# Relative-position band product narrowed to its distinct columns, with the repeated column expanded during PSUM evacuation

A Trainium2 kernel in raw Bass, reviewed for correctness before it was run.

## The reference

~~~python
import numpy as np
import jax
import jax.numpy as jnp
def _softmax(x, axis=-1):
    return jax.nn.softmax(x, axis=axis)
def _gelu(x):
    return jax.nn.gelu(x, approximate=True)
def _silu(x):
    return jax.nn.silu(x)
def _sigmoid(x):
    return jax.nn.sigmoid(x)
def _layernorm(x, axis=-1, eps=1e-05):
    m = jnp.mean(x, axis=axis, keepdims=True)
    v = jnp.var(x, axis=axis, keepdims=True)
    return (x - m) / jnp.sqrt(v + eps)
def _scatter_add(tgt, idx, src, axis=0):
    return tgt.at[idx].add(src)
def _segment_sum(src, seg, n):
    return jax.ops.segment_sum(src, seg, n)
kernel_name = 'mk_seq_postln_d1_jaxref_r4_c38f5d'
def setup_inputs(seed: int=0):
    np.random.seed(seed)
    _w = jnp.asarray
    def _L0_attn_setup():
        import jax, jax.numpy as jnp
        import numpy as np
        import math
        B, L, E, H, K = (4, 256, 256, 16, 64)
        D = E // H
        def _attend(q, in_proj_weight, in_proj_bias, out_w, out_b, rel_pe):
            b, l, e = q.shape
            h, d = (H, D)
            qkv = q @ in_proj_weight.T + in_proj_bias
            qh, kh, vh = jnp.split(qkv, 3, axis=-1)
            qh = qh.reshape(b, l, h, d).transpose(0, 2, 1, 3)
            kh = kh.reshape(b, l, h, d).transpose(0, 2, 1, 3)
            vh = vh.reshape(b, l, h, d).transpose(0, 2, 1, 3)
            qh = qh / math.sqrt(d)
            scores = jnp.einsum('bhid,bhjd->bhij', qh, kh)
            pos = jnp.arange(l)
            rel = jnp.clip(pos[None, :] - pos[:, None], -K, K) + K
            bias_r = jnp.einsum('bhid,rd->bhir', qh, rel_pe)
            bias = jnp.take_along_axis(bias_r, jnp.broadcast_to(rel[None, None], (b, h, l, l)), axis=-1)
            attn = jax.nn.softmax(scores + bias, axis=-1)
            out = jnp.einsum('bhij,bhjd->bhid', attn, vh)
            out = out.transpose(0, 2, 1, 3).reshape(b, l, e)
            return out @ out_w.T + out_b
        key = jax.random.key(seed)
        ks = jax.random.split(key, 4)
        s = 1.0 / math.sqrt(E)
        return {'q': jax.random.normal(ks[0], (B, L, E), dtype=jnp.float32), 'in_proj_weight': jax.random.normal(ks[1], (3 * E, E), dtype=jnp.float32) * s, 'in_proj_bias': jnp.zeros((3 * E,), dtype=jnp.float32), 'out_w': jax.random.normal(ks[2], (E, E), dtype=jnp.float32) * s, 'out_b': jnp.zeros((E,), dtype=jnp.float32), 'rel_pe': jax.random.normal(ks[3], (2 * K + 1, D), dtype=jnp.float32) * (1.0 / math.sqrt(D))}
    _L0_attn_in = _L0_attn_setup()
    def _L0_ffn_setup():
        import jax, jax.numpy as jnp
        import numpy as np
        def _binarize(w):
            alpha = jax.lax.stop_gradient(jnp.mean(jnp.abs(w), axis=1, keepdims=True))
            bw = alpha * jnp.sign(w)
            return w + jax.lax.stop_gradient(bw - w)
        key = jax.random.key(seed)
        k1, k2, k3, k4, k5 = jax.random.split(key, 5)
        D, H = (256, 1024)
        x = jax.random.normal(k1, (64, 196, D), dtype=jnp.float32)
        w1 = jax.random.normal(k2, (H, D), dtype=jnp.float32) * 0.02
        b1 = jax.random.normal(k3, (H,), dtype=jnp.float32) * 0.02
        w2 = jax.random.normal(k4, (D, H), dtype=jnp.float32) * 0.02
        b2 = jax.random.normal(k5, (D,), dtype=jnp.float32) * 0.02
        return {'x': x, 'w1': w1, 'b1': b1, 'w2': w2, 'b2': b2}
    _L0_ffn_in = _L0_ffn_setup()
    _d = {'L0_attn_q': _L0_attn_in['q'], 'L0_attn_in_proj_weight': _L0_attn_in['in_proj_weight'], 'L0_attn_in_proj_bias': _L0_attn_in['in_proj_bias'], 'L0_attn_out_w': _L0_attn_in['out_w'], 'L0_attn_out_b': _L0_attn_in['out_b'], 'L0_attn_rel_pe': _L0_attn_in['rel_pe'], 'L0_ffn_w1': _L0_ffn_in['w1'], 'L0_ffn_b1': _L0_ffn_in['b1'], 'L0_ffn_w2': _L0_ffn_in['w2'], 'L0_ffn_b2': _L0_ffn_in['b2']}
    _x0 = _d['L0_attn_q']
    _d['L0_attn_q'] = jax.random.normal(jax.random.fold_in(jax.random.key(seed), 1), (8, 1024, 256), dtype=_x0.dtype)
    del _x0
    return _d
def reference(L0_attn_q, L0_attn_in_proj_weight, L0_attn_in_proj_bias, L0_attn_out_w, L0_attn_out_b, L0_attn_rel_pe, L0_ffn_w1, L0_ffn_b1, L0_ffn_w2, L0_ffn_b2):
    def _L0_attn_ref(q, in_proj_weight, in_proj_bias, out_w, out_b, rel_pe):
        import jax, jax.numpy as jnp
        import numpy as np
        import math
        B, L, E, H, K = (4, 256, 256, 16, 64)
        D = E // H
        def _attend(q, in_proj_weight, in_proj_bias, out_w, out_b, rel_pe):
            b, l, e = q.shape
            h, d = (H, D)
            qkv = q @ in_proj_weight.T + in_proj_bias
            qh, kh, vh = jnp.split(qkv, 3, axis=-1)
            qh = qh.reshape(b, l, h, d).transpose(0, 2, 1, 3)
            kh = kh.reshape(b, l, h, d).transpose(0, 2, 1, 3)
            vh = vh.reshape(b, l, h, d).transpose(0, 2, 1, 3)
            qh = qh / math.sqrt(d)
            scores = jnp.einsum('bhid,bhjd->bhij', qh, kh)
            pos = jnp.arange(l)
            rel = jnp.clip(pos[None, :] - pos[:, None], -K, K) + K
            bias_r = jnp.einsum('bhid,rd->bhir', qh, rel_pe)
            bias = jnp.take_along_axis(bias_r, jnp.broadcast_to(rel[None, None], (b, h, l, l)), axis=-1)
            attn = jax.nn.softmax(scores + bias, axis=-1)
            out = jnp.einsum('bhij,bhjd->bhid', attn, vh)
            out = out.transpose(0, 2, 1, 3).reshape(b, l, e)
            return out @ out_w.T + out_b
        return _attend(q, in_proj_weight, in_proj_bias, out_w, out_b, rel_pe)
    def _L0_ffn_ref(x, w1, b1, w2, b2):
        import jax, jax.numpy as jnp
        import numpy as np
        def _binarize(w):
            alpha = jax.lax.stop_gradient(jnp.mean(jnp.abs(w), axis=1, keepdims=True))
            bw = alpha * jnp.sign(w)
            return w + jax.lax.stop_gradient(bw - w)
        bw1 = _binarize(w1)
        h = jnp.einsum('bsd,hd->bsh', x, bw1) + b1
        h = jax.nn.gelu(h, approximate=False)
        bw2 = _binarize(w2)
        out = jnp.einsum('bsh,dh->bsd', h, bw2) + b2
        return out
    x = L0_attn_q
    x = _layernorm(x + _L0_attn_ref(x, L0_attn_in_proj_weight, L0_attn_in_proj_bias, L0_attn_out_w, L0_attn_out_b, L0_attn_rel_pe), axis=-1)
    x = _layernorm(x + _L0_ffn_ref(x, L0_ffn_w1, L0_ffn_b1, L0_ffn_w2, L0_ffn_b2), axis=-1)
    return x
_drawn_inputs = setup_inputs
def setup_inputs(seed=0):
    import zlib
    import numpy as np
    out = dict(_drawn_inputs(seed))
    spreads = {'L0_attn_in_proj_bias': (0.0, 0.1), 'L0_attn_out_b': (0.0, 0.1)}
    factors = {'L0_attn_rel_pe': 5.861, 'L0_ffn_b1': 8.0, 'L0_ffn_b2': 2.923}
    for name, (base, spread) in spreads.items():
        noise = np.random.default_rng([zlib.crc32(name.encode()), seed]).standard_normal(out[name].shape)
        drawn = base * np.exp(spread * noise) if base else spread * noise
        out[name] = jnp.asarray(drawn.astype(out[name].dtype))
    for name, factor in factors.items():
        out[name] = (out[name] * factor).astype(out[name].dtype)
    return out
~~~

## The kernel before

This version passed the check below.

Parts that the change does not touch are left out, as marked.

~~~python
from contextlib import ExitStack
import concourse.bass as bass
from concourse import mybir
F32 = mybir.dt.float32
BF16 = mybir.dt.bfloat16
ALU = mybir.AluOpType
ACT = mybir.ActivationFunctionType
AX_X = mybir.AxisListType.X
P = 128
TERM_Q = (0, 0, 1, 0, 2, 1)
TERM_K = (0, 1, 0, 2, 0, 1)
TERMS = len(TERM_Q)
PARTS = 3
LOWEST = -3.0e38
def flat(ap, offset, dims):
    return bass.AP(tensor=ap.tensor, offset=ap.offset + offset, ap=[list(d) for d in dims])
def over(ap, count, at):
    dims = [list(d) for d in ap.ap]
    return bass.AP(tensor=ap.tensor, offset=ap.offset, ap=dims[:at] + [[0, count]] + dims[at:])
def post_ln_block(nc, x, w_in, b_in, w_out, b_out, rel, w1, b1, w2, b2, out):
    B, T, E = x.shape
    R, D = rel.shape
    H = E // D
    HID = w1.shape[0]
    REACH = R // 2
    NT = T // P
    HG = 4
    NG = H // HG
    G = B * NG
    KE = E // P
    KH = HID // P
    PAD = 32
    HALF = REACH
    ROWS = TERMS * D
    QROWS = ROWS + 2
    EPS = 1e-5
    assert R == P + 1 and D * HG * 2 == P and KE == 2 and T % 512 == 0
    outer = ExitStack()
    with outer:
        def sem_in(ctx, name):
            return ctx.enter_context(nc.semaphore(name))
        def sb_in(ctx, name, shape, dt):
            return ctx.enter_context(nc.sbuf_tensor(name, shape, dt))
        split_scr = nc.dram_tensor("split_scr", [3, PARTS, G, HG * D, T], BF16).ap()
        v_scr = nc.dram_tensor("v_scr", [G, P, NT, HG * PAD], F32).ap()
        BAND_ROW = 3 * P
        band_scr = nc.dram_tensor("band_scr", [2 * HG * NT * P + 1, BAND_ROW], F32).ap()
        o_scr = nc.dram_tensor("o_scr", [B, H, D + 1, T], F32).ap()
        inverse_scr = nc.dram_tensor("inverse_scr", [B * T // 512, H, 512], F32).ap()
# ... lines 50 to 60 left out
        with ExitStack() as ctx:
# ... lines 62 to 74 left out
            bank = [ctx.enter_context(nc.psum_tensor(f"bank{i}", [P, 512], F32)) for i in range(8)]
            with ExitStack() as c0:
# ... lines 77 to 133 left out
                def _(act):
                    def evacuate(n):
                        src, dst = jobs[n]
                        act.wait_ge(s_tr, n + 1)
                        nc.scalar.activation(dst, bank[n % 8][:, 0:len(src) * P], ACT.Copy).then_inc(s_eva, 1)
                    act.dma_start(b_col[:], b_in[0:2 * E].rearrange("(j p) -> p j", p=P),
                                  allow_slow_non_contiguous=True).then_inc(s_small, 16)
# ... lines 141 to 173 left out
                def _(dve):
# ... lines 175 to 205 left out
                    for j in range(2):
                        nc.vector.tensor_copy(alpha2_wide[:, j, :], over(alpha2[:, j], P, 1)).then_inc(s_src, 1)
                    for n in range(9, len(jobs), 2):
                        evacuate(n)
                    for j in range(KH):
                        nc.vector.tensor_tensor_reduce(out=junk1[:, j, :], in0=w1_s[:, j, :], in1=sgn1[:, j, :],
                                                       scale=1.0 / E, scalar=0.0, op0=ALU.mult, op1=ALU.add,
                                                       accum_out=alpha1[:, j:j + 1])
                @block.tensor
                def _(pe):
                    pe.wait_ge(s_set, 4)
                    pe.wait_ge(s_win, 16)
                    for n, (src, dst) in enumerate(jobs):
# ... lines 219 to 224 left out
                        if n >= 8:
                            pe.wait_ge(s_evd if n % 2 else s_eva, (n - 8) // 2 + 1)
                        for j, a in enumerate(src):
                            last = nc.tensor.transpose(bank[n % 8][:, j * P:(j + 1) * P], a, ident[:])
                        last.then_inc(s_tr, 1)
            WHOLES = 6
# ... lines 231 to 235 left out
            PRODUCTS = 12
            token = sb("token", [P, 4], F32)
            K_CHUNKS = [(w, m, half) for m in range(2) for half in range(2) for w in (1, 2)]
            Q_CHUNKS = [(0, m, half) for m in range(2) for half in range(2)]
            CHUNKS = len(K_CHUNKS) + len(Q_CHUNKS)
            V_AFTER = (6, 7, 8, 9)
            STORES = 3 * PARTS + NG
# ... lines 243 to 277 left out
            def _(sp):
# ... lines 279 to 305 left out
                sp.wait_ge(s_zero, 16 * (2 * HG + 1))
            @block.tensor
            def _(pe):
                with pe.Fori(0, B // 2) as i:
                    for a in range(2):
                        b = i * 2 + a
                        job = 0
                        def free_bank():
# ... lines 314 to 317 left out
                            elif job < 12:
                                pe.wait_ge(s_xev, b * 4 + (job - 7))
                            else:
                                pe.wait_ge(s_chunk, b * CHUNKS + (CHUNKS + 2 * (job - 11)))
                            return bank[job % 8]
                        pe.wait_ge(s_x[a], i * 16 + 16)
                        for half in range(2):
                            for kt in range(KE):
                                dst = free_bank()
                                for j in range(4):
                                    last = nc.tensor.transpose(dst[:, j * P:(j + 1) * P],
                                                               x_s[:, a, half * 4 + j, kt * P:(kt + 1) * P], ident[:])
                                last.then_inc(s_turned, 1)
                                job += 1
                        pe.wait_ge(s_xev, b * 4 + 4)
                        for what in (1, 2, 0):
                            if what == 2:
                                for n0 in range(0, NT, 2):
                                    dst = free_bank()
                                    for n in (n0, n0 + 1):
                                        for kt in range(KE):
                                            last = nc.tensor.matmul(dst[:, (n - n0) * E:(n - n0 + 1) * E],
                                                                    xT[:, a, kt, n * P:(n + 1) * P],
                                                                    wT[:, kt, 2 * E:3 * E],
# ... lines 342 to 344 left out
                                continue
                            shift = HALF if what == 0 else 0
                            for m in range(2):
                                for half in range(2):
                                    dst = free_bank()
                                    for kt in range(KE):
                                        c0 = shift + half * 512
                                        last = nc.tensor.matmul(dst[:, :],
                                                                wT[:, kt, what * E + m * P:what * E + (m + 1) * P],
                                                                xT[:, a, kt, c0:c0 + 512],
# ... lines 355 to 358 left out
            def _(act):
                with act.Fori(0, B // 2) as i:
                    for a in range(2):
                        b = i * 2 + a
                        job = 0
                        for half in range(2):
                            for kt in range(KE):
                                act.wait_ge(s_turned, b * 4 + (8 + job + 1))
                                if half == 1:
                                    nc.scalar.activation(xT[:, a, kt, 0:HALF], bank[job][:, 512 - HALF:512], ACT.Copy)
                                last = nc.scalar.activation(xT[:, a, kt, HALF + half * 512:HALF + (half + 1) * 512],
                                                            bank[job][:, :], ACT.Copy)
                                last.then_inc(s_xev, 1)
                                job += 1
                        act.wait_ge(s_store[a], i * 16 * STORES + 16 * STORES)
                        chunk = 0
                        for what in (1, 0):
                            job = (12, 4)[what]
                            for m in range(2):
                                for half in range(2):
                                    act.wait_ge(s_job, b * PRODUCTS + (job - 3))
                                    src = bank[job % 8]
                                    kinds = [(0, [(0, 512, bq_col, float(D) ** -0.5)])] if what == 0 else [
                                        (1, [(0, HALF, bk_right, 1.0), (HALF, 512, bk_left, 1.0)] if half == 0
                                         else [(0, 512, bk_left, 1.0)]),
                                        (2, [(0, 512, bk_right, 1.0)])]
                                    for w, pieces in kinds:
# ... lines 386 to 431 left out
        with ExitStack() as ctx:
# ... lines 433 to 436 left out
            KBUF = 3
            IP = NT // 2
            UNITS = IP * NT
            ITEMS = NT * HG
            CH = ITEMS // 2
            CHUNK_EVERY = UNITS // CH
            CHUNK_AT = 1
            CHUNKS_AHEAD = CH * 5 // 8
            PROLOGUE_CH = CH + CHUNKS_AHEAD
            PAIR_ITEMS = ITEMS // IP
            assert ITEMS == UNITS
            BAND_READS = [16 * HG // 2 * (2 if t == NT - 1 else 1) for t in range(NT)]
            UNROLL = 6
            LOOPS = (G - 2) // UNROLL
# ... lines 451 to 457 left out
            BANDS_OUT = 4
            assert CH % BANDS_OUT == 0
            band_out = sb("band_out", [P, BANDS_OUT, 2, 2 * P], F32)
            probs = sb("probs", [P, 2, HG, 2 * P], F32)
            partial_max = sb("partial_max", [P, 2, ITEMS], F32)
# ... lines 463 to 466 left out
            weigh_ps = [ctx.enter_context(nc.psum_tensor(f"weigh_ps{a}", [P, HG, 2 * P], F32)) for a in range(2)]
            look_ps = [ctx.enter_context(nc.psum_tensor(f"look_ps{a}", [P, 512], F32)) for a in range(2)]
            band_ps = ctx.enter_context(nc.psum_tensor("band_ps", [P, 2, 2 * P], F32))
            sum_ps = ctx.enter_context(nc.psum_tensor("sum_ps", [P, 2 * P], F32))
# ... lines 471 to 476 left out
            s_bp = sem("band_product_ready")
            s_be = sem("band_product_read")
            s_bw = [sem(f"band_written{a}") for a in range(BANDS_OUT)]
            s_b = [sem(f"band_in{t}") for t in range(NT)]
            s_look = [sem(f"look_ready{a}") for a in range(2)]
# ... lines 482 to 492 left out
            def key_kind(n, t):
                return 0 if n <= t + 1 else 1
            def look_pieces(t):
                pieces = []
                for pos in range(NT):
                    n = (t + pos) % NT
                    kind, half = key_kind(n, t), pos // 4
                    last = pieces[-1] if pieces else None
                    if last and last[0] == half and last[2] == kind and last[3] + last[4] == n:
                        last[4] += 1
                    else:
                        pieces.append([half, pos % 4 * P, kind, n, 1])
                return pieces
            def chunk_of(j):
                n = (j + CHUNKS_AHEAD) % CH
                ahead = 1 if j + CHUNKS_AHEAD < CH else 2
                return ahead, n // 2, 2 * (n % 2)
            def wait_apart(eng, *waits):
# ... lines 511 to 521 left out
            def _(sp):
                def load_queries(s, k, pair):
                    col = slice(pair * 2 * P, (pair + 1) * 2 * P)
                    for t in range(TERMS):
                        sp.dma_start(queries[t * D:(t + 1) * D, k % 2, pair],
                                     split_scr[0, TERM_Q[t], s].rearrange("(h d) t -> d h t", h=HG)[:, :, col]
                                     ).then_inc(s_q[k % 2][pair], 16)
                def write_band(s, j, k, tile, h0):
                    sp.wait_ge(s_be, s * CH + (j + 1))
                    a = j % BANDS_OUT
                    sp.dma_start(flat(band_scr, (((k % 2) * HG + h0) * NT + tile) * P * BAND_ROW + P,
                                      [[BAND_ROW, P], [NT * P * BAND_ROW, 2], [1, 2 * P]]),
                                 band_out[:, a]).then_inc(s_bw[a], 16)
                def read_band(s, j, k, tile, h0):
                    a = j % BANDS_OUT
                    written = s * (16 * CH // BANDS_OUT) + 16 * (j // BANDS_OUT + 1)
                    sp.wait_ge(s_bw[a], written)
                    base = (((k % 2) * HG + h0) * NT + tile) * P * BAND_ROW + P
                    def read(c0, c1, offset):
                        sp.dma_start(band[:, k % 2, tile, h0:h0 + 2, c0:c1],
                                     flat(band_scr, base + offset,
                                          [[BAND_ROW - 1, P], [NT * P * BAND_ROW, 2], [1, c1 - c0]])
# ... lines 544 to 546 left out
                    elif tile == NT - 1:
                        read(0, P, 0)
                        read(P, P + HALF, 2 * P)
                    else:
                        read(0, 2 * P, 0)
                def load_minus_max(s, k, pair):
# ... lines 553 to 564 left out
                def step(s, k, look=True, ahead=True):
                    def move_band(j, to_dram):
                        d, tile, h0 = chunk_of(j)
                        if look if d == 1 else ahead:
                            if to_dram:
                                write_band(s, PROLOGUE_CH + j, k + d, tile, h0)
                            else:
                                read_band(s, PROLOGUE_CH + j, k + d, tile, h0)
                    for u in range(1, UNITS + 1):
                        if u % NT == 0 and ahead:
# ... lines 575 to 580 left out
                        if u == UNITS:
                            move_band(CH - 1, to_dram=False)
                            store_sums(s, IP - 1)
                        if u == 3:
# ... lines 585 to 589 left out
                def read_prologue_band(j):
                    read_band(0, j, j // CH, j % CH // 2, 2 * (j % 2))
                load_queries(0, 0, 0)
                load_queries(0, 0, 1)
                for j in range(PROLOGUE_CH):
                    if j % 4 == 2 and j // 4 + 2 < 2 * IP:
                        load_queries((j // 4 + 2) // IP, (j // 4 + 2) // IP, (j // 4 + 2) % IP)
                    tile, h0 = j % CH // 2, 2 * (j % 2)
                    write_band(0, j, j // CH, tile, h0)
                    if j >= 2:
                        read_prologue_band(j - 2)
                for j in (PROLOGUE_CH - 2, PROLOGUE_CH - 1):
                    read_prologue_band(j)
                for pair in range(IP - 1):
                    load_minus_max(0, 0, pair)
                with sp.Fori(0, LOOPS) as i:
                    for k in range(UNROLL):
                        step(i * UNROLL + k, k)
                step(G - 2, G - 2, ahead=False)
                step(G - 1, G - 1, look=False, ahead=False)
                for pair in range(IP):
                    sp.wait_ge(s_ho[pair], 16 * HG * (G + 1))
            @block.gpsimd
            def _(pool):
                def load_values(s, k):
                    pool.dma_start(values[:, k % 2], v_scr[s]).then_inc(s_v[k % 2], 16)
                nc.gpsimd.memset(no_band, 0.0).then_inc(s_set, 1)
                pool.wait_ge(s_set, 1)
                for a in range(2):
                    nc.gpsimd.memset(band[:, a, 0, :, 0:HALF], 0.0).then_inc(s_set, 1)
                    nc.gpsimd.memset(band[:, a, NT - 1, :, P + HALF:2 * P], 0.0).then_inc(s_set, 1)
                load_values(0, 0)
                load_keys(pool, 1, 1, s_keys[1])
                pool.wait_ge(s_set, 5)
                for a in range(KBUF):
                    nc.gpsimd.memset(keys[ROWS:QROWS, a], 1.0).then_inc(s_set, 1)
                pool.wait_ge(s_set, 5 + KBUF)
                nc.gpsimd.memset(token[:, 0:1], 0.0).then_inc(s_ws, 1)
                for pair in range(IP):
                    nc.gpsimd.memset(token[:, pair + 1:pair + 2], 0.0).then_inc(s_ho[pair], 16 * HG)
                def step(s, k, ahead=True):
                    wait_apart(pool, (s_sc, s * UNITS + 1))
                    load_values(s + 1, k + 1)
                    if ahead:
                        load_keys(pool, s + 2, k + 2, s_keys[(k + 2) % KBUF])
                with pool.Fori(0, LOOPS) as i:
                    for k in range(UNROLL):
                        step(i * UNROLL + k, k)
                step(G - 2, G - 2, ahead=False)
            @block.scalar
            def _(act):
                def copy_band(s, j):
                    act.wait_ge(s_bp, s * CH + (j + 1))
                    if j >= BANDS_OUT:
                        act.wait_ge(s_bw[j % BANDS_OUT], s * (16 * CH // BANDS_OUT) + 16 * (j // BANDS_OUT))
                    nc.scalar.activation(band_out[:, j % BANDS_OUT], band_ps[:], ACT.Copy).then_inc(s_be, 1)
                def copy_sums(s, pair):
                    act.wait_ge(s_av, s * IP + (pair + 1))
                    act.wait_ge(s_ho[pair], s * (16 * HG) + 16 * HG)
                    nc.scalar.activation(weighted_s[:, pair], sum_ps[:], ACT.Copy).then_inc(s_ws, 1)
                def step(s, k, look=True, ahead=True):
                    for u in range(UNITS):
                        act.wait_ge(s_sc, s * UNITS + (u + 1))
                        nc.scalar.activation(probs[:, u % 2], weigh_ps[u % 2][:], ACT.Exp).then_inc(s_pr, 1)
                        if u and u % NT == 0:
                            copy_sums(s, u // NT - 1)
                        j = u // CHUNK_EVERY
                        if u % CHUNK_EVERY == CHUNK_AT and (look if chunk_of(j)[0] == 1 else ahead):
                            copy_band(s, PROLOGUE_CH + j)
                    copy_sums(s, IP - 1)
                for j in range(PROLOGUE_CH):
                    copy_band(0, j)
                    if j < TERMS:
                        load_keys(act, 0, 0, s_keys_first, [j])
                with act.Fori(0, LOOPS) as i:
                    for k in range(UNROLL):
                        step(i * UNROLL + k, k)
                step(G - 2, G - 2, ahead=False)
                step(G - 1, G - 1, look=False, ahead=False)
            @block.vector
            def _(dve):
                def look(s, k, item):
                    tile, h = item // HG, item % HG
                    count = s * ITEMS + (item + 1)
                    col = tile // 2 * PAIR_ITEMS + h * 2 + tile % 2
                    wait_apart(dve, (s_look[0], count), (s_b[tile], (s + 1) * BAND_READS[tile]))
                    mine = band[:, k % 2, tile, h]
                    bias = flat(mine, 0, [mine.ap[0], [no_band.offset - mine.offset, 2], [1, 2 * P]])
                    both = look_ps[0][:].rearrange("p (a c) -> p a c", a=2)
                    nc.vector.tensor_tensor_reduce(
                        out=both, in0=both, in1=bias, scale=1.0, scalar=LOWEST, op0=ALU.add, op1=ALU.max,
                        accum_out=partial_max[:, 0, col:col + 1]).then_inc(s_seen[0], 1)
                    dve.wait_ge(s_look[1], count)
                    nc.vector.reduce_max(partial_max[:, 1, col:col + 1], look_ps[1][:], AX_X).then_inc(s_seen[1], 1)
                def row_maxima(s, pair):
                    col = slice(pair * PAIR_ITEMS, (pair + 1) * PAIR_ITEMS)
                    dve.wait_ge(s_seen[1], s * ITEMS + (pair + 1) * PAIR_ITEMS)
                    nc.vector.tensor_reduce(row_max[:], partial_max[:, :, col].rearrange("p a i -> p i a"), AX_X,
                                            ALU.max).then_inc(s_rm, 1)
                def negate(s, pair):
                    count = s * IP + (pair + 1)
                    turned = look_ps[0][0:PAIR_ITEMS, 0:P]
                    dve.wait_ge(s_rmT, count)
                    nc.vector.tensor_scalar(minus_max[:, pair, 0, :], turned, -1.0, None, ALU.mult).then_inc(s_hi, 1)
                    dve.wait_ge(s_hi, count)
                    nc.vector.scalar_tensor_tensor(out=minus_max[:, pair, 1, :], in0=turned, scalar=-1.0,
                                                   in1=minus_max[:, pair, 0, :], op0=ALU.mult,
                                                   op1=ALU.subtract).then_inc(s_mm, 1)
                def looks(s, k, before=True):
                    for item in range(ITEMS):
                        pair = item // PAIR_ITEMS
                        if item % PAIR_ITEMS == 0 and item:
                            row_maxima(s, pair - 1)
                        look(s, k, item)
                        if item % PAIR_ITEMS == 0 and item:
                            negate(s, pair - 1)
                        if item == 0 and before:
                            negate(s - 1, IP - 1)
                def step(s, k):
                    row_maxima(s, IP - 1)
                    looks(s + 1, k + 1)
                dve.wait_ge(s_set, 5)
                looks(0, 0, before=False)
                with dve.Fori(0, LOOPS) as i:
                    for k in range(UNROLL):
                        step(i * UNROLL + k, k)
                step(G - 2, G - 2)
                row_maxima(G - 1, IP - 1)
                negate(G - 1, IP - 1)
            @block.tensor
            def _(pe):
                def query_tile(k, h, tile):
                    return queries[0:ROWS, k % 2, tile // 2, h, tile % 2 * P:(tile % 2 + 1) * P]
                def band_product(count, k, tile, h0, first=False):
                    if not first:
                        pe.wait_ge(s_be, count)
                    for h in range(2):
                        last = nc.tensor.matmul(band_ps[:, h], query_tile(k, h0 + h, tile),
                                                rel_terms[:, 0:2 * P] if tile < NT - 1 else
                                                rel_terms[:].rearrange("p (a c) -> p a c", a=3)[:, 0:3:2],
                                                start=True, stop=True)
                    last.then_inc(s_bp, 1)
                def look(s, k, item, half, first=False):
                    tile, h = item // HG, item % HG
                    if half == 0 and item % PAIR_ITEMS == 1 and not (first and item == 1):
                        pe.wait_ge(s_mm, s * IP + item // PAIR_ITEMS)
                    elif not (first and item == 0):
                        pe.wait_ge(s_seen[half], s * ITEMS + item)
                    for bank, col, kind, n, tiles in look_pieces(tile):
                        if bank == half:
                            last = nc.tensor.matmul(look_ps[half][:, col:col + tiles * P],
                                                    query_tile(k, h, tile),
                                                    keys[0:ROWS, k % KBUF, kind, h, n * P:(n + tiles) * P],
                                                    start=True, stop=True)
                    last.then_inc(s_look[half], 1)
                def turn_max(s, pair, looking=True):
                    pe.wait_ge(s_rm, s * IP + (pair + 1))
                    if looking:
                        pe.wait_ge(s_seen[0], s * ITEMS + ((pair + 1) * PAIR_ITEMS + 1))
                    nc.tensor.transpose(look_ps[0][0:PAIR_ITEMS, 0:P], row_max[:], ident[:]).then_inc(s_rmT, 1)
                def scores(s, k, u, heads=range(HG)):
                    pair, n = u // NT, u % NT
                    for h in heads:
                        dst = weigh_ps[u % 2][:, h]
                        started = False
                        for e in range(2):
                            tile = 2 * pair + e
                            side = (n - tile) % NT
                            if side < 2:
                                nc.tensor.matmul(dst[:, e * P:(e + 1) * P], band[:, k % 2, tile, h, side * P:(side + 1) * P], ident[:],
                                                 is_transpose=True, start=not started, stop=False,
                                                 skip_group_check=True)
                                started = True
                        kinds = [key_kind(n, 2 * pair + e) for e in range(2)]
                        spans = [(0, 2, kinds[0])] if kinds[0] == kinds[1] else [(0, 1, kinds[0]), (1, 2, kinds[1])]
                        for e0, e1, kind in spans:
                            last = nc.tensor.matmul(dst[:, e0 * P:e1 * P], keys[:, k % KBUF, kind, h, n * P:(n + 1) * P],
                                                    queries[:, k % 2, pair, h, e0 * P:e1 * P],
                                                    start=not started, stop=(e1 == 2), skip_group_check=True)
                            started = True
                    if h == HG - 1:
                        last.then_inc(s_sc, 1)
                def weighted(s, k, u):
                    pair, n = u // NT, u % NT
                    pe.wait_ge(s_pr, s * UNITS + (u + 1))
                    if n == 0:
                        pe.wait_ge(s_ws, s * IP + (pair + 1))
                    for h in range(HG):
                        last = nc.tensor.matmul(sum_ps[h * PAD:(h + 1) * PAD, :],
                                                values[:, k % 2, n, h * PAD:(h + 1) * PAD], probs[:, u % 2, h],
                                                start=(n == 0), stop=(n == NT - 1), tile_position=(0, h * PAD))
                    if n == NT - 1:
                        last.then_inc(s_av, 1)
                def step(s, k, look_on=True, ahead=True):
                    pe.wait_ge(s_v[k % 2], (s + (2 - k % 2)) * 8)
                    for u in range(UNITS):
# ... lines 786 to 789 left out
                        if turns:
                            if u > 1:
                                turn_max(s + 1, u // PAIR_ITEMS - 1)
                            else:
                                turn_max(s, IP - 1, looking=look_on)
                        scores(s, k, u, range(HG - 1, HG))
# ... lines 796 to 802 left out
                        j = u // CHUNK_EVERY
                        d, tile, h0 = chunk_of(j)
                        if u % CHUNK_EVERY == CHUNK_AT and (look_on if d == 1 else ahead):
                            if tile % 2 == 0 and h0 == 0:
                                pe.wait_ge(s_q[(k + d) % 2][tile // 2], query_count(s + d, k + d))
                            band_product(s * CH + (PROLOGUE_CH + j), k + d, tile, h0)
                        if u:
                            weighted(s, k, u - 1)
# ... lines 811 to 817 left out
                def key_count(s, k):
                    return (s - k % KBUF + (KBUF if k % KBUF else 0)) * (16 * 2 * TERMS // KBUF)
                AHEAD = 5
                for item in range(-AHEAD, ITEMS):
                    j = item + AHEAD
                    if j < PROLOGUE_CH:
                        tile, h0 = j % CH // 2, 2 * (j % 2)
                        if j % 4 == 0:
                            pe.wait_ge(s_q[j // CH][tile // 2], 16 * TERMS)
                        band_product(j, j // CH, tile, h0, first=(j == 0))
                    if item < 0:
                        continue
# ... lines 830 to 841 left out
        with ExitStack() as ctx:
# ... lines 843 to 846 left out
            TOK = 512
            TT = TOK // P
            IT = B * T // TOK
            HM = P // D
            SPREAD = P // H
            assert KH == 2 * TT and T == 2 * TOK and IT % 2 == 0 and IT >= 8
            INNER = (IT - 4) // 2
# ... lines 854 to 877 left out
            DVE_MIDDLES = range(1, KH, 2)
            att_ps = ctx.enter_context(nc.psum_tensor("att_ps", [P, TT, E], F32))
            turn_ps = ctx.enter_context(nc.psum_tensor("turn_ps", [P, KE, TOK], F32))
            hid_ps = [ctx.enter_context(nc.psum_tensor(f"hid_ps{a}", [P, TOK], F32)) for a in range(2)]
            out_ps = ctx.enter_context(nc.psum_tensor("out_ps", [P, TT, E], F32))
# ... lines 883 to 922 left out
            def _(sp):
                def load(it, b, a, first=False):
# ... lines 925 to 940 left out
                    for m in range(KE):
                        sp.dma_start(inverse_wide[:, a, m], over(inverse_scr[it, m * HM:(m + 1) * HM, :], D, 1)
                                     ).then_inc(s_inv[a], 16)
                load(0, 0, 0, first=True)
# ... lines 945 to 949 left out
            def _(pool):
# ... lines 951 to 964 left out
                def residual(it, a, first=False):
                    pool.wait_ge(s_x[a], (it + (2 - a)) * 8)
                    if not first:
                        pool.wait_ge(s_y, it - 1)
                    nc.gpsimd.tensor_tensor(x_bo[:, a], x_in[:, a], over(bo_row[:], TT, 1), ALU.add).then_inc(s_xb, 1)
                def skip(it, a, early=False):
                    pool.wait_ge(s_x1, it + 1)
                    if not early:
                        pool.wait_ge(s_z, it - 1)
                    nc.gpsimd.tensor_tensor(x1_b2[:, a], x1[:, a], over(b2_row[:], TT, 1), ALU.add).then_inc(s_x1b, 1)
                def add_skip(it, a):
                    pool.wait_ge(s_zp, it + 1)
# ... lines 977 to 1003 left out
                with pool.Fori(0, INNER) as i:
                    for a in (1, 0):
                        iteration(i * 2 + (1 if a else 2), a)
                iteration(IT - 3, 1, ahead=False)
                iteration(IT - 2, 0, ahead=False)
# ... lines 1009 to 1011 left out
            def _(dve):
# ... lines 1013 to 1017 left out
                def scale(it, a):
                    dve.wait_ge(s_ff, it + 2)
                    dve.wait_ge(s_fin, it + 1)
                    nc.vector.tensor_tensor(z[:, a], out_ps[:], over(alpha2_row[:], TT, 1), ALU.mult).then_inc(s_zp, 1)
                def split_hidden(it):
                    for j in range(KH + 1):
# ... lines 1024 to 1032 left out
                        if j:
                            if j - 1 in DVE_MIDDLES:
                                dve.wait_ge(s_gmd, it * (KH // 2) + j // 2)
                            else:
                                dve.wait_ge(s_gm, it * (KH // 2) + (j + 1) // 2)
                            nc.vector.tensor_tensor(hidden[:, 2, j - 1], gelu_rest[:, (j - 1) % 2],
# ... lines 1039 to 1054 left out
                def norms(n, z_of=None, y_of=None, early=False):
# ... lines 1056 to 1071 left out
                    dve.sem_inc(s_passed, 1)
                    cols = range(0 if y_of is not None else TT, 2 * TT if z_of is not None else TT)
                    for t in cols:
                        last = nc.vector.bn_aggr(mean_var[:, t, :], stats[:, t, :])
# ... lines 1076 to 1090 left out
                def iteration(it, a, before=True, turns=True, ahead=True, inverts=True):
# ... lines 1092 to 1096 left out
                    if turns:
                        split_x1T(it + 1, 1 - a, between=(it + 2, a) if ahead else None)
                    if before or ahead:
                        norms(it + 2, z_of=(it - 1, 1 - a) if before else None, y_of=(it + 2, a) if ahead else None)
                dve.wait_ge(s_set, 1)
                invert(0, 0, first=True)
# ... lines 1103 to 1110 left out
                with dve.Fori(0, INNER) as i:
                    for a in (1, 0):
                        iteration(i * 2 + (1 if a else 2), a)
                iteration(IT - 3, 1, inverts=False)
                iteration(IT - 2, 0, ahead=False, inverts=False)
# ... lines 1116 to 1119 left out
            def _(act):
# ... lines 1121 to 1135 left out
                def copy_turned(it, a):
                    act.wait_ge(s_turn, it + 1)
                    nc.scalar.activation(x1T[:, a, 0], turn_ps[:], ACT.Copy).then_inc(s_xh, 1)
                    act.wait_ge(s_xr, it + 1)
                    nc.scalar.activation(x1T[:, a, 1], x1T_rest[:], ACT.Copy).then_inc(s_xm, 1)
                def finish(it, a):
                    act.wait_ge(s_shift, it + 4)
# ... lines 1143 to 1175 left out
                for a in range(2):
                    act.wait_ge(s_out[a], 16 + 16 * IT // 2)
            @block.tensor
            def _(pe):
                def project(it, a, first=False, tiles=range(TT)):
# ... lines 1181 to 1184 left out
                    for t in tiles:
                        for m in range(KE):
                            last = nc.tensor.matmul(att_ps[:, t], heads[:, a, m, t * P:(t + 1) * P], woT[:, m],
                                                    start=(m == 0), stop=(m == KE - 1))
                    if TT - 1 in tiles:
# ... lines 1190 to 1242 left out
_INS = ['L0_attn_q', 'L0_attn_in_proj_weight', 'L0_attn_in_proj_bias', 'L0_attn_out_w', 'L0_attn_out_b',
        'L0_attn_rel_pe', 'L0_ffn_w1', 'L0_ffn_b1', 'L0_ffn_w2', 'L0_ffn_b2']
_OUTS = [((8, 1024, 256), 'float32')]
def kernel(**inputs):
# ... lines 1247 to 1252 left out
    for name in _INS:
        a = _np.ascontiguousarray(inputs[name])
        arrays[f"in_{name}_dram"] = a
        args.append(nc.dram_tensor(f"in_{name}_dram", a.shape, _mybir.dt.from_np(a.dtype), kind="ExternalInput").ap())
    for i, (shape, dtype) in enumerate(_OUTS):
        dt = _mybir.dt.from_np(_np.dtype(dtype))
        args.append(nc.dram_tensor(f"out_{i}_dram", shape, dt, kind="ExternalOutput").ap())
# ... lines 1260 to 1264 left out
~~~

## The change

For every query tile except the last, the right half of the relative-bias band holds one value repeated, because distances past the reach are clipped to one table row. The change has TensorE compute only the first P + 1 columns per head. ScalarE then fills the right half of `band_out` by reading column P of `band_ps` with a zero step. The last tile keeps its full two-block product and its single copy, so the DRAM band layout and all semaphore counts stay as they were.

~~~diff
--- before.py
+++ after.py
@@ -641,9 +641,15 @@
                 def copy_band(s, j):
                     act.wait_ge(s_bp, s * CH + (j + 1))
                     if j >= BANDS_OUT:
                         act.wait_ge(s_bw[j % BANDS_OUT], s * (16 * CH // BANDS_OUT) + 16 * (j // BANDS_OUT))
-                    nc.scalar.activation(band_out[:, j % BANDS_OUT], band_ps[:], ACT.Copy).then_inc(s_be, 1)
+                    out_s = band_out[:, j % BANDS_OUT]
+                    if j % CH // 2 == NT - 1:
+                        nc.scalar.activation(out_s, band_ps[:], ACT.Copy).then_inc(s_be, 1)
+                    else:
+                        nc.scalar.activation(out_s[:, :, 0:P], band_ps[:, :, 0:P], ACT.Copy)
+                        nc.scalar.activation(out_s[:, :, P:2 * P], over(band_ps[:, :, P], P, 2),
+                                             ACT.Copy).then_inc(s_be, 1)
                 def copy_sums(s, pair):
                     act.wait_ge(s_av, s * IP + (pair + 1))
                     act.wait_ge(s_ho[pair], s * (16 * HG) + 16 * HG)
                     nc.scalar.activation(weighted_s[:, pair], sum_ps[:], ACT.Copy).then_inc(s_ws, 1)
@@ -723,12 +729,15 @@
                 def band_product(count, k, tile, h0, first=False):
                     if not first:
                         pe.wait_ge(s_be, count)
                     for h in range(2):
-                        last = nc.tensor.matmul(band_ps[:, h], query_tile(k, h0 + h, tile),
-                                                rel_terms[:, 0:2 * P] if tile < NT - 1 else
-                                                rel_terms[:].rearrange("p (a c) -> p a c", a=3)[:, 0:3:2],
-                                                start=True, stop=True)
+                        if tile == NT - 1:
+                            last = nc.tensor.matmul(band_ps[:, h], query_tile(k, h0 + h, tile),
+                                                    rel_terms[:].rearrange("p (a c) -> p a c", a=3)[:, 0:3:2],
+                                                    start=True, stop=True)
+                        else:
+                            last = nc.tensor.matmul(band_ps[:, h, 0:P + 1], query_tile(k, h0 + h, tile),
+                                                    rel_terms[:, 0:P + 1], start=True, stop=True)
                     last.then_inc(s_bp, 1)
                 def look(s, k, item, half, first=False):
                     tile, h = item // HG, item % HG
                     if half == 0 and item % PAIR_ITEMS == 1 and not (first and item == 1):
~~~

## The check

The check is the build for the chip, then a run in the instruction-level simulator with its race detector on. The run must end, and the outputs must be finite and agree with the reference within bounds. The ways it can end:

A. it passes
B. a data race: two accesses to the same memory (SBUF, PSUM or DRAM) that nothing orders, a PSUM bank conflict among them
C. a semaphore race: a wait that different increments can meet, or an increment or clear that is not ordered with a wait and can change what the wait sees
D. deadlock or hang: instructions wait on each other for ever, whether the build finds the cycle, the simulator stops, or the run times out
E. NaN or inf turns up in an output or on the way
F. wrong values: finite, but they differ from the reference by more than the check allows
G. a read of memory that was never written or still holds another tile's data, or an access out of bounds
H. the build refuses the kernel: no space, an operand or instruction that the hardware rules do not allow, or a check of the builder such as low-precision accumulation
I. the chip stops the program with an error

## The review, before the run

**Does column P stand for columns P..2P-1?** This is the premise that matters most, because the lines that fill `rel_terms` are not shown.
- `read_band` walks rows with step `BAND_ROW - 1`, so `band[p, c]` takes written column c - p.
- With keys shifted by `HALF`, column c of query tile t is token 128t - 64 + c, so the clipped index is clip(c - p, 0, 128).
- Partition 0 reads columns up to 255, so every column from 128 to 255 must already have meant index 128 in the passing version.
- Column 128 is read at c = p + 128, so it holds the right value. The broadcast reproduces the old values up to identical arithmetic.

**The last tile.** It uses blocks 0 and 2 of `rel_terms`, and block 2 varies by column. It keeps the 2P-wide matmul and the full copy.

**Do PE and ACT agree on the tile?**
- PE uses `tile` from `chunk_of(j)`, with n = (j + 10) % 16 and tile n // 2.
- ACT is called with `PROLOGUE_CH + j` = 26 + j and tests `j % CH // 2`. (26 + j) % 16 = (j + 10) % 16, so the tile is the same.
- In the prologue both use `j % CH // 2`. Chunks with n = 14 and 15 take the full branch on both sides.

**Unwritten PSUM.** In the narrow branch PE writes columns 0..128 of each head. ACT reads 0..127 and column 128. Columns 129..255 are not read until a full product writes them.

**Accumulation bits.** `band_ps` is [128, 2, 256] fp32, one 2 KiB bank. Each matmul is a complete group with `start=True, stop=True`. The second start clears bits for the first head but not its data, as before, and nothing accumulates.

**Semaphore counts.** Each branch of `copy_band` increments `s_be` once per chunk. PE's `pe.wait_ge(s_be, count)` and SP's `s * CH + (j + 1)` keep their meaning. `s_bp` still rises once per product and `s_bw` is untouched.

**The uncounted first copy.** Only the second activation carries `then_inc(s_be, 1)`. ScalarE is strict FIFO, so its completion covers the first. The passing code relies on the same form: the activation into `xT[:, a, kt, 0:HALF]` has no increment, and the next one raises `s_xev`. That earlier case covers both PE's read of the output and reuse of the source bank.

**Overlap of the two writes.** They cover `[:, :, 0:P]` and `[:, :, P:2P]`: interleaved ranges, but disjoint elements. The passing last-tile band reads already issue two unordered DMAs with interleaved columns, so the detector tolerates this. Neither activation reads the other's output.

**`band_out` reuse.** The `s_bw[j % BANDS_OUT]` wait precedes both activations, so the old DMA read has finished.

**Shapes and operands.**
- `band_ps[:, :, P]` drops the last dim, as `alpha2[:, j]` does elsewhere. `over(..., P, 2)` gives [[partition, 128], [256, 2], [0, 128]], matching the [128, 2, 128] output.
- The partition dim still leads with its own row step. A zero-step element dim is already used on VectorE and GpSimd inputs. This is its first visible use on a ScalarE PSUM read, and no shown rule forbids it.
- A 129-column output fits the bank and writes fp32. Operand partitions are unchanged, with `ROWS` = 96.

**Deadlock.** No wait is added or moved.

The place that deserves the least trust is the zero-step PSUM operand together with the unseen construction of block 1 of `rel_terms`. The old read pattern closes the second concern.

Chances: A 93%, B 1.5%, C 0.5%, D 0.5%, E 0.5%, F 2%, G 0.5%, H 1.3%, I 0.2%.

Forecast: A

## The result

The version passed the check.

## Which parts matter

Each of these was run through the same check:

- the change without its part at lines 645 to 645 (from `nc.scalar.activation(band_out[:, j % BANDS_OUT], band_ps[:], ACT.Copy)`) of the kernel before: read memory that it had not written, or went out of bounds ("RuntimeError: Attempt to read data for psum tensor band_ps (id: 13) accessed memory that's potentially conflicting with /   - bank6 (line 75, ")
- the change without its part at lines 727 to 730 (from `last = nc.tensor.matmul(band_ps[:, h], query_tile(k, h0 + h, tile),`) of the kernel before: passed the check

## Why

**The two halves of the change lean one way only.** The narrow product writes columns 0..128 of each head: `band_ps[:, h, 0:P + 1]` with P = 128. The old copy reads all 256. With the copy part left out, the check stopped on a read of `band_ps` memory "potentially conflicting with" `bank6`, a PSUM tensor of the first phase. That fits columns 129..255, which the narrow product leaves alone; the message as printed names neither a column nor a trip. With the matmul part left out, every column is written and the check passed, so the new copy works over either product.

**What the copy reads.** The left half reads columns 0..127. The right half reads `over(band_ps[:, :, P], P, 2)`, which is column 128 of each head with step 0 and count 128. Everything read lies inside the 129 columns written. A product of `0:P` would leave column 128 unwritten by narrow products, and the expanded read would touch it (not run).

**Why the repeated value is right.** `read_band` steps rows by `BAND_ROW - 1`, so partition p takes written column c - p. Partition 0 of a middle tile reads columns up to 255. All of those from 128 on must carry the clipped distance index 128. The run with the wide product and the new copy tests this: it replaces columns 128..255 by column 128, and the outputs still agree. It shows agreement within the bounds, not bit equality.

**Both engines choose the same branch.** NT = 8, HG = 4, CH = 16, `CHUNKS_AHEAD` = 10 and `PROLOGUE_CH` = 26.
- PE tests `tile == NT - 1`, where n = (j + 10) % 16 in a step.
- ACT receives 26 + j and tests `j % CH // 2 == NT - 1`; (26 + j) % 16 is the same n.
- Both take the full branch for n = 14 and 15, which in a step are j = 4 and 5.

Without `% CH`, ACT's arguments 26..41 would give 13..20 and never 7. The last tile's chunks in the steps would then be spread from one column, and the values would be wrong (not run). The prologue's 14 and 15 would still match, so the slip would show only after it.

**Ordering and counts.** Each chunk still raises `s_bp` once and `s_be` once. In the narrow branch the single increment sits on the second activation, which reads column P and writes the right half. ScalarE is a strict FIFO queue by the Trainium skill's page on PSUM, and the passing first phase uses the same form for `xT` with `s_xev`. PE's `pe.wait_ge(s_be, count)` therefore covers both reads of `band_ps`. SP's `sp.wait_ge(s_be, s * CH + (j + 1))` covers both writes of `band_out`. An increment on the first activation alone would let PE overwrite column 128, and SP send the row, while the second was still running (not run). The wait on `s_bw[j % BANDS_OUT]` precedes both activations, so the buffer's earlier DMA has finished.

**PSUM bits.** Each head is a complete group, `start=True, stop=True`. The second head's start clears bits over the bank but not data, so the first head's result stays.

**Not settled.** No time is shown, so whether 129 columns and two activations beat 256 columns and one is open. The lines that build `rel_terms` are not printed; the values are supported by the run, not by reading that code.

## On a chip

The build and simulator accepted a ScalarE read of PSUM with a zero element step, but nothing shown measures that access pattern on silicon. The completion of two unsynchronised activations under one increment rests on the strict FIFO queue of the Trainium skill's page on PSUM and on the same form in the first phase's code, not on a chip run of this kernel.

## The review in hindsight

The forecast was right. The deciding step was "Partition 0 reads columns up to 255, so every column from 128 to 255 must already have meant index 128 in the passing version." It recovers the contents of a table whose construction is not printed from how the passing version reads it, and the run with only the new copy agrees.

The second decisive step was "Columns 129..255 are not read until a full product writes them." The run with the old copy kept shows what that line guards against: a read of memory still tied to an earlier bank tensor.

The branch match was worked with numbers, (26 + j) % 16 against (j + 10) % 16, and holds.

One argument was weaker than its wording. Besides noting that the elements are disjoint, the review inferred that the detector tolerates the interleaved writes because two DMAs already write interleaved columns of `band`. That is a precedent for DMA writes, not for activations. Disjoint elements written by one in-order engine were enough.

## What to carry to other kernels

When a producer is narrowed, list every column each consumer still reads and match it against the columns now written; here the narrow product with the old wide copy failed on a stale PSUM read, while the new copy with the old wide product passed. When producer and consumer pick a branch from different counters, reduce both to the same index with real numbers, in the prologue and in the steady loop. When one compute instruction becomes two on the same in-order engine, see that the semaphore increment sits on the last of them; this does not carry over to DMAs, since two DMAs issued from one engine can finish out of order and each needs its own increment.
